# A change to a kernel

A Trainium2 kernel in Tile for eight cores. Each change is traced through the code before it is run; then its result is given, and at the end why.

## The inputs

From the reference program:

~~~python
kernel_name = 'mk_adaln_d1_jaxref_r8_6d157e'
~~~

The reference program's inputs, by name, type and shape, before any split over the cores:

~~~text
L0_attn_x: bfloat16 [2, 1024, 128]
L0_attn_Wk: bfloat16 [128, 128]
L0_attn_Wq: bfloat16 [128, 128]
L0_attn_Wv: bfloat16 [128, 128]
L0_attn_Wo: bfloat16 [128, 128]
L0_attn_bo: bfloat16 [128]
L0_attn_kln_w: bfloat16 [8]
L0_attn_kln_b: bfloat16 [8]
L0_attn_qln_w: bfloat16 [8]
L0_attn_qln_b: bfloat16 [8]
L0_ffn_router_w: bfloat16 [128, 8]
L0_ffn_w1: bfloat16 [8, 128, 512]
L0_ffn_b1: bfloat16 [8, 512]
L0_ffn_w2: bfloat16 [8, 512, 128]
L0_ffn_b2: bfloat16 [8, 128]
L0_c: bfloat16 [2, 128]
L0_wmod: bfloat16 [128, 768]
~~~

## The kernel

This version passes the check below.

~~~python
import numpy as np
import ml_dtypes
import concourse.bass as bass
import concourse.tile as tile
from concourse import mybir
F32 = mybir.dt.float32
BF = mybir.dt.bfloat16
U32 = mybir.dt.uint32
ACT = mybir.ActivationFunctionType
OP = mybir.AluOpType
AX = mybir.AxisListType
ENG = mybir.EngineType
GROUPS = [list(range(8))]
P = 128
EPS = 1e-5
MAX_EXPERTS = ((0, 1, 2), (1, 2))
MASKED = ((3, 4, 5, 6, 7), (3, 4, 5, 6, 7))
def input_shard_spec():
    return {
        "L0_attn_x": ("core_a", None, None),
        "L0_c": ("core_a", None),
    }
def _const_table():
    p = np.arange(P)
    ident = np.eye(P)
    cen = ident - (p[:, None] // 8 == p[None, :] // 8) / 8.0
    blk8 = (p[:, None] // 8 == p[None, :] // 8) / 8.0
    strict = (p[:, None] < p[None, :]) * 1.0
    hm = (p[:, None] // 8 == np.arange(16)[None, :]) * 1.0
    io = np.broadcast_to(np.arange(8.0)[None, :], (P, 8))
    sel = np.array([[1.0 if q in s else 0.0 for s in MAX_EXPERTS] for q in p])
    return np.concatenate([ident, cen, blk8, strict, hm, io, sel], 1).astype(ml_dtypes.bfloat16)
def _core_table():
    out = np.zeros((8, P, P + 24 + 32))
    k = np.arange(P)
    m = np.arange(32)
    for pid in range(8):
        b, j = pid // 4, pid % 4
        out[pid, :, :P] = np.tile(np.where(k[None, :] <= 4 * m[:, None] + j, 0.0, -1.0e30), (4, 1))
        out[pid, :, P + 24 :] = np.where(k[:, None] <= 4 * m[None, :] + j, 3.0e38, 0.0)
        for r in range(8):
            rb, rj = r // 4, r % 4
            out[pid, :, P + r] = rb == b
            out[pid, :, P + 8 + r] = rb == b and rj <= j
            out[pid, :, P + 16 + r] = rb < b
    return out.astype(ml_dtypes.bfloat16)
def kernel(tc: tile.TileContext, ins: dict, outs: list) -> None:
    nc = tc.nc
    x = ins["L0_attn_x"]
    out = outs[0]
    pid = nc.partition_id()
    j = pid % 4
    ctab = nc.inline_tensor(_const_table(), name="ctab")
    ptab = nc.inline_tensor(_core_table(), name="ptab")
    with (
        tc.tile_pool(name="cst", bufs=1) as cst,
        tc.tile_pool(name="wk", bufs=2) as wk,
        tc.tile_pool(name="pp", bufs=6) as pp,
        tc.tile_pool(name="nd", bufs=1, space=bass.MemoryType.PSUM) as ndp,
        tc.tile_pool(name="mm", bufs=3, space=bass.MemoryType.PSUM) as mmp,
    ):
        sc_pool = tc.tile_pool(name="sc", bufs=2, space=bass.MemoryType.PSUM)
        scp = sc_pool.__enter__()
        upp = []
        xa = cst.tile([P, 8, P], BF, name="xa")
        x3 = x[0].rearrange("(k p) d -> p k d", p=P)
        cT = cst.tile([P, 1], BF, name="cT")
        ct = cst.tile([P, 4 * P + 26], BF, name="ct")
        wmod = cst.tile([P, 6 * P], BF, name="wmod")
        wkq = cst.tile([P, 2, P], BF, name="wkq")
        wv = cst.tile([P, P], BF, name="wv")
        nc.sync.dma_start(xa[:, 0:2, :], x3[:, 0:2, :])
        nc.scalar.dma_start(xa[:, 2:4, :], x3[:, 2:4, :])
        nc.scalar.dma_start(cT[:], ins["L0_c"][:, :].rearrange("a d -> d a"))
        nc.sync.dma_start(ct[:], ctab[:, :])
        nc.sync.dma_start(wmod[:, 0 : 2 * P], ins["L0_wmod"][:, 0 : 2 * P])
        nc.sync.dma_start(wkq[:, 0, :], ins["L0_attn_Wk"][:, :])
        nc.sync.dma_start(wkq[:, 1, :], ins["L0_attn_Wq"][:, :])
        nc.sync.dma_start(xa[:, 4:8, :], x3[:, 4:8, :])
        nc.sync.dma_start(wv[:], ins["L0_attn_Wv"][:, :])
        nc.sync.dma_start(wmod[:, 2 * P : 6 * P], ins["L0_wmod"][:, 2 * P : 6 * P])
        ident = ct[:, 0:P]
        cen = ct[:, P : 2 * P]
        blk8 = ct[:, 2 * P : 3 * P]
        strict = ct[:, 3 * P : 4 * P]
        hmask = ct[:, 4 * P : 4 * P + 16]
        eidx = ct[:, 4 * P + 16 : 4 * P + 24]
        esel = ct[:, 4 * P + 24 : 4 * P + 26]
        lnw = cst.tile([P, 4], BF, name="lnw")
        for i, n in enumerate(["L0_attn_kln_w", "L0_attn_qln_w", "L0_attn_qln_b"]):
            src = ins[n][:]
            nc.gpsimd.dma_start(
                lnw[:, i : i + 1],
                bass.AP(tensor=src.tensor, offset=src.offset, ap=[[0, 16], [1, 8], [1, 1]]),
            )
        pt = cst.tile([P, P + 56], BF, name="pt")
        nc.sync.dma_start(pt[:], ptab[bass.ds(pid, 1), :, :].rearrange("a p f -> (a p) f"))
        cmask = pt[:, 0:P]
        cap = pt[:, P + 24 : P + 56]
        wo = cst.tile([P, P], BF, name="wo")
        nc.sync.dma_start(wo[:], ins["L0_attn_Wo"][:, :])
        bo = cst.tile([P, P], BF, name="bo")
        nc.sync.dma_start(bo[:], ins["L0_attn_bo"][:].partition_broadcast(P))
        xq = cst.tile([P, 2, P], BF, name="xq")
        nc.sync.dma_start(
            xq[:].unsqueeze(2),
            x[0].rearrange("(q p j) d -> p q j d", q=2, j=4)[:, :, bass.ds(j, 1), :],
        )
        rw = cst.tile([P, 8], BF, name="rw")
        nc.sync.dma_start(rw[:], ins["L0_ffn_router_w"][:, :])
        b1n = cst.tile([P, 512], BF, name="b1n")
        nc.gpsimd.memset(b1n[:], 0.0)
        nc.sync.dma_start(b1n[0:8, :], ins["L0_ffn_b1"][:, :])
        b2t = cst.tile([P, P], BF, name="b2t")
        nc.gpsimd.memset(b2t[:], 0.0)
        nc.sync.dma_start(b2t[0:8, :], ins["L0_ffn_b2"][:, :])
        w1 = cst.tile([P, 8, 512], BF, name="w1")
        w2 = cst.tile([P, 8, 4, P], BF, name="w2")
        for e in range(0, 8, 2):
            nc.sync.dma_start(w1[:, e : e + 2, :], ins["L0_ffn_w1"][e : e + 2].rearrange("e d f -> d e f"))
            nc.sync.dma_start(
                w2[:, e : e + 2], ins["L0_ffn_w2"][e : e + 2].rearrange("e (p t) d -> p e t d", t=4)
            )
        w1v = w1[:].rearrange("p e (f t) -> p e t f", t=4)
        order = tc.manual_schedule(engines={ENG.PE, ENG.Activation, ENG.DVE, ENG.Pool})
        order.__enter__()
        nc.scalar.preload_act_table_set("natural_log_exp_and_others")
        wz = cst.tile([P, P], BF, name="wz")
        nc.vector.memset(wz[:], 0.0)
        def warm(k):
            wp = mmp.tile([P, P], F32, tag="mm", name="wp")
            for _ in range(4 * k):
                nc.tensor.matmul(wp[:], wz[:], wz[:], start=True, stop=True)
        epsc = cst.tile([P, 1], F32, name="epsc")
        nc.vector.memset(epsc[:], EPS)
        nhalf = cst.tile([P, 1], F32, name="nhalf")
        nc.vector.memset(nhalf[:], -0.5)
        c01 = cst.tile([P, 2, 2], F32, name="c01")
        nc.vector.memset(c01[:, :, 0:1], 0.0)
        nc.vector.memset(c01[:, :, 1:2], 1.0)
        vx = cst.tile([P, 8, 16, 9], BF, name="vx")
        nc.vector.memset(vx[:, :, :, 8:9], 1.0)
        pbd = cst.tile([P, 3, 2, 8, P], BF, name="pbd")
        for i in range(3):
            nc.vector.memset(pbd[:, i, :, :, 0 : 32 * (i + 1)], 0.0)
        ones = cst.tile([P, P], BF, name="ones")
        nc.gpsimd.memset(ones[:], 1.0)
        hmx = cst.tile([P, 16, P], BF, name="hmx")
        def head_masks(hh):
            nc.gpsimd.tensor_copy(
                hmx[:, 8 * hh : 8 * hh + 8], hmask[:, 8 * hh : 8 * hh + 8].unsqueeze(2).to_broadcast([P, 8, P])
            )
        head_masks(0)
        qsc = cst.tile([P, 2], F32, name="qsc")
        kws = wk.tile([P, 1], F32, name="kws")
        nc.gpsimd.tensor_scalar(kws[:], lnw[:, 0:1], 8.0 ** -0.5, None, OP.mult)
        nc.gpsimd.tensor_tensor(qsc[:], lnw[:, 1:3], kws[:].to_broadcast([P, 2]), OP.mult)
        kone = cst.tile([P, 1], F32, name="kone")
        bnd = wk.tile([P, 2], F32, name="bnd")
        bt = cst.tile([P, 1], BF, name="bt")
        flag = cst.tile([P, 1], mybir.dt.int32, name="flag")
        nc.gpsimd.tensor_tensor(bnd[:], qsc[:], qsc[:], OP.mult)
        nc.gpsimd.tensor_scalar(bnd[:, 0:1], bnd[:, 0:1], 8.0, None, OP.mult)
        nc.gpsimd.tensor_tensor(bt[:], bnd[:, 0:1], bnd[:, 1:2], OP.add)
        shq = cst.tile([P, 2, P], F32, name="shq")
        nc.gpsimd.memset(kone[:], 0.0)
        nc.gpsimd.tensor_copy(
            shq[:].rearrange("p a b -> p (a b)"), qsc[:, 1:2].to_broadcast([P, 2 * P])
        )
        head_masks(1)
        es = cst.tile([P, 2], F32, name="es")
        idf = cst.tile([P, P], F32, name="idf")
        nc.gpsimd.tensor_copy(es[:], esel)
        nc.gpsimd.tensor_copy(idf[:], ident)
        st = wk.tile([P, 8, 6], F32, name="st")
        mv = wk.tile([P, 8, 2], F32, name="mv")
        rs = wk.tile([P, 8], F32, name="rs")
        xn = cst.tile([P, 8, P], BF, name="xn")
        hT = cst.tile([P, 8, P], BF, name="hT")
        def ln_stats(hf):
            for kt in range(4 * hf, 4 * hf + 4):
                nc.vector.bn_stats(st[:, kt, :], xa[:, kt, :])
            for kt in range(4 * hf, 4 * hf + 4):
                nc.vector.bn_aggr(mv[:, kt, :], st[:, kt, :])
        def ln_rs(hf):
            ks = slice(4 * hf, 4 * hf + 4)
            nc.scalar.activation(rs[:, ks], mv[:, ks, 1], ACT.Ln, bias=epsc[:])
            nc.scalar.activation(rs[:, ks], rs[:, ks], ACT.Exp, scale=-0.5)
        def ln_xn(eng, kt):
            eng.tensor_scalar(
                xn[:, kt, :], xa[:, kt, :], mv[:, kt, 0:1], rs[:, kt : kt + 1], OP.subtract, OP.mult
            )
        def ln_tp(kt, tp):
            nc.tensor.transpose(tp[:, kt % 4, :], xn[:, kt, :], ident)
        def ln_h(k0, k1, tp):
            nc.vector.tensor_scalar(
                hT[:, k0:k1, :], tp[:, k0 % 4 : k0 % 4 + k1 - k0, :], mc[:, 1:2], mc[:, 0:1], OP.mult, OP.add
            )
        se = wk.tile([P, 1], F32, name="se")
        sil = cst.tile([P, 1], BF, name="sil")
        mc = cst.tile([P, 4], F32, name="mc")
        def modulation(g):
            modc = mmp.tile([P, 2], F32, tag="mm", name="modc")
            for n in range(2):
                i = 3 * g + n
                nc.tensor.matmul(modc[:, n : n + 1], wmod[:, i * P : (i + 1) * P], sil[:], start=True, stop=True)
            nc.vector.tensor_tensor(mc[:, 2 * g : 2 * g + 2], modc[:], c01[:, 0, :], OP.add)
        gg = cst.tile([P, 2, P], F32, name="gg")
        wog = cst.tile([P, P], BF, name="wog")
        xqg = cst.tile([P, 2, P], F32, name="xqg")
        silb = cst.tile([P, P], BF, name="silb")
        grow = []
        def gates_mm():
            grow.append(mmp.tile([P, 2, P], F32, tag="mm", name="modr"))
            for g in range(2):
                nc.tensor.matmul(
                    grow[0][:, g, :], silb[:], wmod[:, (2 + 3 * g) * P : (3 + 3 * g) * P], start=True, stop=True
                )
        def gates():
            h = wk.tile([P, 2, P], F32, name="h")
            ab = wk.tile([P, 2, P], F32, name="ab")
            nc.vector.tensor_scalar(h[:], grow[0][:], 0.0, 0.5, OP.is_ge, OP.subtract)
            nc.vector.scalar_tensor_tensor(ab[:], h[:], 4.0, grow[0][:], OP.mult, OP.mult)
            nc.vector.scalar_tensor_tensor(gg[:], ab[:], 0.5, h[:], OP.max, OP.mult)
            nc.gpsimd.tensor_tensor(wog[:], wo[:], gg[:, 0, :], OP.mult)
            bog = wk.tile([P, P], F32, name="bog")
            nc.gpsimd.tensor_tensor(bog[:], bo[:], gg[:, 0, :], OP.mult)
            for qt in range(2):
                nc.gpsimd.tensor_tensor(xqg[:, qt, :], xq[:, qt, :], bog[:], OP.add)
        wT = cst.tile([P, 2, P], BF, name="wT")
        wc = cst.tile([P, 2, P], BF, name="wc")
        kT = cst.tile([P, 8, P], BF, name="kT")
        qp = cst.tile([P, 2, P], BF, name="qp")
        qm = cst.tile([P, 2, 16, P], BF, name="qm")
        hTj = hT[:].rearrange("p k (m j) -> p k m j", j=4)
        wq = cst.tile([P, 224], BF, name="wq")
        nc.vector.memset(wq[:], 0.0)
        def idle(k):
            for _ in range(k):
                nc.tensor.matmul(ndt[:, 288:512], wz[:], wq[:], start=False, stop=False, skip_group_check=True)
        class KProj:
            def __init__(self, k0, k1, pool, tag):
                self.k0, self.k1, self.n = k0, k1, (k1 - k0) * P
                self.pool, self.tag = pool, tag
            def mm(self):
                self.pt = self.pool.tile([P, 2, self.n], F32, tag=self.tag, name="kps")
                self.ps, self.vs = self.pt[:, 0, :], self.pt[:, 1, :]
                nc.tensor.matmul(
                    self.ps[:],
                    wc[:, 0, :],
                    hT[:, self.k0 : self.k1, :].rearrange("p a b -> p (a b)"),
                    start=True,
                    stop=True,
                )
            def sq(self):
                self.sqt = wk.tile([P, self.n], BF, tag="sq", name="sq", bufs=3)
                nc.scalar.activation(self.sqt[:], self.ps[:], ACT.Square)
            def var(self):
                nc.tensor.matmul(self.vs[:], blk8, self.sqt[:], start=True, stop=True)
            def ln(self):
                self.rk = wk.tile([P, self.n], F32, tag="rk", name="rk", bufs=3)
                nc.scalar.activation(self.rk[:], self.vs[:], ACT.Ln, bias=epsc[:])
            def exp(self):
                nc.scalar.activation(self.rk[:], self.rk[:], ACT.Exp, scale=-0.5)
            def mul(self):
                nc.vector.tensor_tensor(
                    kT[:, self.k0 : self.k1, :].rearrange("p a b -> p (a b)"), self.ps[:], self.rk[:], OP.mult
                )
            def plus(self):
                kk = kT[:, self.k0 : self.k1, :]
                nc.vector.tensor_scalar(kk, kk, kone[:], None, OP.add)
        class QProj(KProj):
            def __init__(self, qt):
                KProj.__init__(self, 0, 1, mmp, "mm")
                self.qt = qt
            def mm(self):
                self.pt = mmp.tile([P, 2, P], F32, tag="mm", name="qps")
                self.ps, self.vs = self.pt[:, 0, :], self.pt[:, 1, :]
                nc.tensor.matmul(
                    self.ps[:].rearrange("p (a b c) -> p a b c", b=32, c=1),
                    wc[:, 1, :],
                    hTj[:, 4 * self.qt : 4 * self.qt + 4, :, bass.ds(j, 1)],
                    start=True,
                    stop=True,
                )
            def mul(self):
                self.qh = wk.tile([P, P], F32, name="qh")
                nc.vector.tensor_tensor(self.qh[:], self.ps[:], self.rk[:], OP.mult)
            def aff(self):
                nc.vector.scalar_tensor_tensor(
                    qp[:, self.qt, :], self.qh[:], qsc[:, 0:1], shq[:, self.qt, :], OP.mult, OP.add
                )
        def mask_q(qt, h0, h1, eng=nc.vector):
            eng.tensor_tensor(
                qm[:, qt, h0:h1, :],
                qp[:, qt, :].unsqueeze(1).to_broadcast([P, h1 - h0, P]),
                hmx[:, h0:h1, :],
                OP.mult,
            )
        class VProj:
            def __init__(self, hf):
                self.hf = hf
            def mm(self):
                pool, tag = (scp, "sc") if self.hf == 0 else (mmp, "mm")
                self.ps = pool.tile([P, 4, P], F32, tag=tag, name="vps")
                for kt in range(4):
                    nc.tensor.matmul(self.ps[:, kt, :], hT[:, 4 * self.hf + kt, :], wv[:], start=True, stop=True)
            def ev(self, act):
                k = 4 * self.hf
                o = vx[:, k : k + 4, :, 0:8].rearrange("p k h i -> p (k h) i")
                i = self.ps[:].rearrange("p k (h i) -> p (k h) i", i=8)
                if act:
                    nc.scalar.activation(o, i, ACT.Copy)
                else:
                    nc.vector.tensor_copy(o, i)
        ndt = ndp.tile([P, 512], F32, name="nd")
        nd = ndt[:, 0 : 2 * 16 * 9].rearrange("p (q h i) -> p q h i", q=2, h=16)
        units = [(0, hh, kt) for hh in range(2) for kt in range(4)]
        units += [(1, 0, kt) for kt in (0, 1, 2, 7, 6, 5, 4, 3)]
        units += [(1, 1, kt) for kt in (0, 1, 7, 6, 5, 4, 2, 3)]
        spt = {}
        ppt = {}
        def scores(u, c):
            qt, hh, kt = units[u]
            m0 = max(0, 32 * (kt - 4 * qt))
            if u == 0:
                spt[u, c] = mmp.tile([P, 4, P], F32, tag="mm", name="s0")[:]
            elif c == 0:
                s = scp.tile([P, 8, P], F32, tag="sc", name="s")
                spt[u, 0], spt[u, 1] = s[:, 0:4], s[:, 4:8]
                spt[u] = s
            nc.tensor.matmul(
                spt[u, c][:, :, m0:P],
                kT[:, kt, :],
                qm[:, qt, 8 * hh + 4 * c : 8 * hh + 4 * c + 4, m0:P],
                start=True,
                stop=True,
                skip_group_check=True,
            )
        def expo(u):
            qt, hh, kt = units[u]
            i = kt - 4 * qt
            m0 = max(0, 32 * i)
            if i <= 0:
                pb = pp.tile([P, 8, P], BF, tag="pb", name="pb")[:]
            else:
                pb = pbd[:, i - 1, hh]
            if u == 0:
                for c in range(2):
                    nc.scalar.activation(pb[:, 4 * c : 4 * c + 4, :], spt[u, c], ACT.Exp)
            else:
                nc.scalar.activation(pb[:, :, m0:P], spt.pop(u)[:, :, m0:P], ACT.Exp)
            ppt[u] = pb
        def causal(u):
            qt, hh, kt = units[u]
            if kt >= 4 * qt:
                m0 = 32 * (kt - 4 * qt)
                pb = ppt[u][:, :, m0 : m0 + 32]
                nc.vector.tensor_tensor(pb, pb, cap.unsqueeze(1).to_broadcast([P, 8, 32]), OP.min)
        def av(u):
            qt, hh, kt = units[u]
            pb = ppt.pop(u)
            for h in range(8):
                nc.tensor.matmul(
                    nd[:, qt, 8 * hh + h, :],
                    pb[:, h, :],
                    vx[:, kt, 8 * hh + h, :],
                    start=h == 0 and (u == 0 or units[u - 1][0] < qt),
                    stop=h == 7 and (u + 1 == len(units) or units[u + 1][0] > qt),
                    skip_group_check=True,
                )
        x1 = cst.tile([P, 2, P], F32, name="x1")
        h2T = cst.tile([P, 2, P], BF, name="h2T")
        em32 = cst.tile([P, 2, 8], F32, name="em32")
        emp = cst.tile([P, 2, P], BF, name="emp")
        nc.gpsimd.memset(emp[:], 0.0)
        gk = cst.tile([P, 2], F32, name="gk")
        acc = cst.tile([P, 2, P], F32, name="acc")
        class Post:
            def __init__(self, qt):
                self.qt = qt
            def norm(self):
                rd = wk.tile([P, 16], F32, name="rd")
                nc.vector.reciprocal(rd[:], nd[:, self.qt, :, 8])
                self.o = wk.tile([P, 16, 8], BF, name="o")
                nc.vector.tensor_tensor(
                    self.o[:], nd[:, self.qt, :, 0:8], rd[:].unsqueeze(2).to_broadcast([P, 16, 8]), OP.mult
                )
            def tr(self):
                otp = mmp.tile([P, P], BF, tag="mm", name="otp")
                nc.tensor.transpose(otp[:], self.o[:].rearrange("p h i -> p (h i)"), ident)
                self.oT = wk.tile([P, P], BF, name="oT")
                nc.vector.tensor_copy(self.oT[:], otp[:])
            def wo(self):
                op = mmp.tile([P, P], F32, tag="mm", name="op")
                nc.tensor.matmul(op[:], self.oT[:], wog[:], start=True, stop=True)
                xr = x1[:, self.qt, :]
                nc.vector.tensor_tensor(xr, op[:], xqg[:, self.qt, :], OP.add)
                s2 = wk.tile([P, 6], F32, name="s2")
                self.m2 = wk.tile([P, 2], F32, name="m2")
                nc.vector.bn_stats(s2[:], xr)
                nc.vector.bn_aggr(self.m2[:], s2[:])
            def ln(self):
                self.r2 = wk.tile([P, 1], F32, name="r2")
                nc.scalar.activation(self.r2[:], self.m2[:, 1:2], ACT.Ln, bias=epsc[:])
                nc.scalar.activation(self.r2[:], self.r2[:], ACT.Exp, scale=-0.5)
            def hn(self):
                self.h = wk.tile([P, P], BF, name="hn")
                nc.vector.tensor_scalar(
                    self.h[:], x1[:, self.qt, :], self.m2[:, 0:1], self.r2[:], OP.subtract, OP.mult
                )
            def tr2(self):
                tp = mmp.tile([P, P], BF, tag="mm", name="tp2")
                nc.tensor.transpose(tp[:], self.h[:], ident)
                nc.vector.tensor_scalar(h2T[:, self.qt, :], tp[:], mc[:, 3:4], mc[:, 2:3], OP.mult, OP.add)
        class Route:
            def __init__(self, qt):
                self.qt = qt
            def mm(self):
                self.lg = mmp.tile([P, 8], F32, tag="mm", name="lg")
                nc.tensor.matmul(self.lg[:], h2T[:, self.qt, :], rw[:], start=True, stop=True)
            def pick(self):
                qt = self.qt
                self.mx = wk.tile([P, 8], F32, name="mx")
                nc.vector.max(self.mx[:], self.lg[:])
                ix = wk.tile([P, 8], U32, name="ix")
                nc.vector.max_index(ix[:], self.mx[:], self.lg[:])
                ixf = wk.tile([P, 1], F32, name="ixf")
                nc.vector.tensor_copy(ixf[:], ix[:, 0:1])
                nc.vector.tensor_scalar(emp[:, qt, 0:8], eidx, ixf[:], None, OP.is_equal)
                nc.vector.tensor_copy(em32[:, qt, :], emp[:, qt, 0:8])
                self.nmx = wk.tile([P, 1], F32, name="nmx")
                nc.vector.tensor_scalar(self.nmx[:], self.mx[:, 0:1], -1.0, None, OP.mult)
            def gate(self):
                ex = wk.tile([P, 8], F32, name="ex")
                sm = wk.tile([P, 1], F32, name="sm")
                nc.scalar.activation(ex[:], self.lg[:], ACT.Exp, bias=self.nmx[:], accum_out=sm[:])
                nc.vector.reciprocal(gk[:, self.qt : self.qt + 1], sm[:])
            def bias_tp(self):
                etp = mmp.tile([P, P], BF, tag="mm", name="etp")
                nc.tensor.transpose(etp[:], emp[:, self.qt, :], ident)
                self.etp = etp
            def bias_ev(self):
                self.eT = wk.tile([P, P], BF, name="eT")
                nc.vector.tensor_copy(self.eT[:], self.etp[:])
        rk_in = cst.tile([P, 2, P], BF, name="rk_in")
        rk_row = cst.tile([P, 2, P], BF, name="rk_row")
        rk_all = cst.tile([P, P], BF, name="rk_all")
        def rank_weights():
            for b in range(2):
                own = pt[:, P + 4 * b : P + 4 * b + 1].to_broadcast([P, P])
                nc.gpsimd.tensor_tensor(rk_in[:, b, :], strict, own, OP.mult)
                nc.gpsimd.tensor_copy(rk_row[:, b, :], own)
            nc.gpsimd.tensor_copy(rk_all[:], pt[:, P + 16 : P + 17].to_broadcast([P, P]))
        b1t = cst.tile([P, 8, 4], BF, name="b1t")
        b1f = cst.tile([P, 8, 4], F32, name="b1f")
        nb1 = cst.tile([P, 8, 4], F32, name="nb1")
        cb = cst.tile([P, 2, P], BF, name="cb")
        bsb = cst.tile([P, P], F32, name="bsb")
        nc.gpsimd.memset(bsb[:], 0.0)
        big = cst.tile([P, 8, 512], BF, name="big")
        bigv = big[:].rearrange("p e (f t) -> p e t f", t=4)
        far = cst.tile([P, 8], F32, name="far")
        ggb = cst.tile([P, 1, P], BF, name="ggb")
        def scale_w2(e):
            nc.gpsimd.tensor_tensor(
                w2[:, e], w2[:, e], ggb[:, 0, :].unsqueeze(1).to_broadcast([P, 4, P]), OP.mult
            )
        def bias_row(e):
            nc.gpsimd.tensor_scalar(big[:, e, :], b1n[:], idf[:, e : e + 1], far[:, e : e + 1], OP.mult, OP.add)
        def bias_scale():
            nc.gpsimd.tensor_copy(ggb[:, 0, :], gg[:, 1, :])
            nc.gpsimd.tensor_scalar(far[:], ident[:, 0:8], 1.0, 1.0e30, OP.subtract, OP.mult)
            for f, es_ in ((scale_w2, (0, 1)), (bias_row, (3, 4)), (scale_w2, (2, 3, 4)), (bias_row, (5, 6, 7)),
                           (scale_w2, (5, 6, 7))):
                for e in es_:
                    f(e)
            rank_weights()
        def bias_in():
            btp0 = mmp.tile([P, 4, P], BF, tag="mm", name="btp0")
            for t in range(4):
                nc.tensor.transpose(btp0[:, t, :], b1n[:].rearrange("e (f t) -> e t f", t=4)[:, t, :], ident)
            nc.vector.tensor_copy(b1t[:].rearrange("p e t -> p t e"), btp0[:, :, 0:8])
            nc.gpsimd.tensor_scalar(nb1[:], b1t[:], -1.0, None, OP.mult)
            nc.gpsimd.tensor_copy(b1f[:], b1t[:])
        def bias_mid(k):
            bps = mmp.tile([P, 2], F32, tag="mm", name="bps")
            for e in (2 * k, 2 * k + 1):
                for f in range(4):
                    nc.tensor.matmul(
                        bps[:, e % 2 : e % 2 + 1], w2[:, e, f, :], b1t[:, e, f : f + 1], start=f == 0, stop=f == 3
                    )
            nc.vector.tensor_copy(bsb[:, 2 * k : 2 * k + 2], bps[:])
        def bias_out():
            btp = mmp.tile([P, P], F32, tag="mm", name="btp")
            nc.tensor.transpose(btp[:], bsb[:], idf[:])
            for qt in range(2):
                cbr = wk.tile([P, P], BF, name="cbr")
                nc.vector.scalar_tensor_tensor(cbr[:], btp[:], es[:, qt : qt + 1], b2t[:], OP.mult, OP.add)
                nc.vector.tensor_tensor(cb[:, qt, :], cbr[:], ggb[:, 0, :], OP.mult)
        hps, yps, hpp, ysum = {}, {}, {}, {}
        def moe_up(qt, e):
            masked = e in MASKED[qt]
            pool, tag = (upp[0], "up") if upp else (mmp, "mm")
            hp = pool.tile([P, 4, P], F32, tag=tag, name="hp")[:]
            h1 = wk.tile([P, 4, P], BF, name="h1", bufs=6)
            for f in range(4):
                nc.tensor.matmul(
                    hp[:, f, :],
                    w1v[:, e, f, :],
                    h2T[:, qt, :],
                    start=f == 0,
                    stop=not masked and f == 3,
                    skip_group_check=True,
                )
            hpp[qt, e] = hp, h1
        def moe_mask(qt, e):
            hp = hpp[qt, e][0]
            for f in range(4):
                nc.tensor.matmul(
                    hp[:, f, :], bigv[:, e, f, :], routes[qt].eT[:], start=False, stop=f == 3, skip_group_check=True
                )
        def moe_relu(qt, e, eng, fs=range(4)):
            hp, h1 = hpp[qt, e]
            if e in MASKED[qt]:
                if eng is nc.scalar:
                    nc.scalar.activation(h1[:], hp, ACT.Relu)
                else:
                    nc.vector.tensor_scalar(h1[:], hp, 0.0, None, OP.max)
            elif e not in MAX_EXPERTS[qt]:
                for f in fs:
                    nc.scalar.activation(h1[:, f, :], hp[:, f, :], ACT.Relu, bias=b1f[:, e, f : f + 1])
            else:
                nc.vector.tensor_tensor(h1[:], hp, nb1[:, e, :].unsqueeze(2).to_broadcast([P, 4, P]), OP.max)
            hps[qt, e] = h1
        def moe_down(qt, e):
            h1 = hps.pop((qt, e))
            yp = mmp.tile([P, P], F32, tag="mm", name="yp")
            for f in range(4):
                nc.tensor.matmul(yp[:], h1[:, f, :], w2[:, e, f, :], start=f == 0, stop=f == 3)
            yps[qt, e] = yp
        def sum_bias(qt):
            ysum[qt] = mmp.tile([P, P], F32, tag="mm", name="ysum")
            nc.tensor.matmul(ysum[qt][:], routes[qt].eT[:], cb[:, qt, :], start=True, stop=False)
        def moe_sum(qt, e):
            h1 = hps.pop((qt, e))
            for f in range(4):
                nc.tensor.matmul(
                    ysum[qt][:], h1[:, f, :], w2[:, e, f, :], start=False, stop=(e, f) == (MASKED[qt][-1], 3)
                )
        def moe_acc(qt, e):
            yp, a, g = yps.pop((qt, e))[:], acc[:, qt, :], em32[:, qt, e : e + 1]
            if e == 0:
                nc.vector.tensor_scalar(a, yp, g, None, OP.mult)
            else:
                nc.vector.scalar_tensor_tensor(a, yp, g, a, OP.mult, OP.add)
        def shift_scores():
            va = wk.tile([P, 4], F32, name="va")
            nc.vector.tensor_scalar(va[:], mv[:, 4:8, 1], EPS, None, OP.add)
            nc.gpsimd.tensor_tensor(rs[:, 4:8], va[:], nhalf[:].to_broadcast([P, 4]), OP.pow)
            t4 = ndt[:].rearrange("p (a b) -> p a b", b=P)
            for kt in range(4, 8):
                ln_xn(nc.vector, kt)
                nc.tensor.matmul(t4[:, kt % 4, :], xn[:, kt, :], ident, start=True, stop=True)
            ln_h(4, 8, t4)
            def normed(w, rhs, n, o):
                t = ndt[:, 0 : 2 * n].rearrange("p (a b) -> p a b", b=n)
                a = wk.tile([P, n], F32, tag="nra", name="nra")
                b = wk.tile([P, n], BF, tag="nrb", name="nrb")
                v = wk.tile([P, n], F32, tag="nrv", name="nrv")
                ps = t[:, 0, :]
                nc.tensor.matmul(
                    ps if n == 2 * P else ps.rearrange("p (a b c) -> p a b c", b=32, c=1), w, rhs, start=True, stop=True
                )
                nc.vector.tensor_copy(a[:], ps)
                nc.vector.tensor_tensor(b[:], a[:], a[:], OP.mult)
                nc.tensor.matmul(t[:, 1, :], blk8, b[:], start=True, stop=True)
                nc.vector.tensor_scalar(v[:], t[:, 1, :], EPS, None, OP.add)
                nc.gpsimd.tensor_tensor(v[:], v[:], nhalf[:].to_broadcast([P, n]), OP.pow)
                nc.vector.tensor_tensor(o, a[:], v[:], OP.mult)
            for k in range(0, 8, 2):
                kr = slice(k, k + 2)
                normed(
                    wc[:, 0, :],
                    hT[:, kr, :].rearrange("p a b -> p (a b)"),
                    2 * P,
                    kT[:, kr, :].rearrange("p a b -> p (a b)"),
                )
            mtab = wk.tile([P, 4, P], BF, name="mtab")
            nid = wk.tile([P, P], BF, name="nid")
            nc.vector.memset(mtab[:], 0.0)
            for i in range(4):
                r = slice(32 * i, 32 * i + 32)
                if i:
                    nc.vector.memset(mtab[0 : 32 * i, i, :], -1.0e30)
                nc.vector.tensor_copy(mtab[r, i, :], cmask[r, :])
            nc.vector.tensor_scalar(nid[:], ident, -0.125, None, OP.mult)
            for qt in range(2):
                qn = wk.tile([P, P], F32, name="qn")
                normed(wc[:, 1, :], hTj[:, 4 * qt : 4 * qt + 4, :, bass.ds(j, 1)], P, qn[:])
                nc.vector.tensor_scalar(qp[:, qt, :], qn[:], qsc[:, 0:1], qsc[:, 1:2], OP.mult, OP.add)
                mask_q(qt, 0, 16)
                mx = wk.tile([P, 2, 16], F32, name="mxs")
                for h in range(16):
                    for c in range(qt + 1):
                        nc.tensor.matmul(
                            t4, qm[:, qt, h, :], kT[:, 4 * c : 4 * c + 4, :], start=True, stop=c < qt
                        )
                        if c == qt:
                            nc.tensor.matmul(t4, ident, mtab[:], start=False, stop=True)
                        nc.vector.tensor_reduce(
                            mx[:, c, h : h + 1], ndt[:], AX.X, OP.max
                        )
                if qt:
                    nc.vector.tensor_tensor(mx[:, 0, :], mx[:, 0, :], mx[:, 1, :], OP.max)
                mxx = wk.tile([P, 16, 8], BF, name="mxx")
                nc.vector.tensor_copy(mxx[:], mx[:, 0, :].unsqueeze(2).to_broadcast([P, 16, 8]))
                t = ndt[:, 0:P]
                nc.tensor.matmul(t, cen, qp[:, qt, :], start=True, stop=False)
                nc.tensor.matmul(t, mxx[:].rearrange("p h i -> p (h i)"), nid[:], start=False, stop=True)
                nc.vector.tensor_tensor(qn[:], t, qp[:, qt, :], OP.subtract)
                nc.vector.tensor_tensor(shq[:, qt, :], shq[:, qt, :], qn[:], OP.add)
            nc.vector.memset(kone[:], 1.0)
        q0, q1 = QProj(0), QProj(1)
        ka, kb = KProj(0, 2, mmp, "mm"), KProj(2, 4, scp, "sc")
        kc, kd = KProj(4, 6, mmp, "mm"), KProj(6, 8, mmp, "mm")
        v0, v1 = VProj(0), VProj(1)
        warm(8)
        nc.scalar.activation(se[:], cT[:], ACT.Exp, scale=-1.0)
        ln_stats(0)
        ln_rs(0)
        nc.vector.tensor_scalar(se[:], se[:], 1.0, None, OP.add)
        nc.vector.reciprocal(se[:], se[:])
        nc.vector.tensor_tensor(sil[:], se[:], cT[:], OP.mult)
        ln_xn(nc.vector, 0)
        modulation(0)
        wtp = scp.tile([P, 2, P], BF, tag="sc", name="wtp")
        for a in range(2):
            nc.tensor.transpose(wtp[:, a, :], wkq[:, a, :], ident)
        nc.scalar.activation(wT[:], wtp[:], ACT.Copy)
        tpa = mmp.tile([P, 4, P], BF, tag="mm", name="tpa")
        tpb = mmp.tile([P, 4, P], BF, tag="mm", name="tpb")
        warm(1)
        ln_tp(0, tpa)
        ln_xn(nc.vector, 1)
        ln_tp(1, tpa)
        ln_xn(nc.vector, 2)
        wcp = scp.tile([P, 2, P], F32, tag="sc", name="wcp")
        for a in range(2):
            nc.tensor.matmul(wcp[:, a, :], wT[:, a, :], cen, start=True, stop=True)
        nc.scalar.activation(wc[:], wcp[:], ACT.Copy)
        ln_tp(2, tpb)
        ln_h(0, 2, tpa)
        ln_xn(nc.vector, 3)
        warm(1)
        ln_tp(3, tpb)
        ln_h(2, 4, tpb)
        warm(1)
        bps_ = mmp.tile([P, 1], F32, tag="mm", name="bps_")
        nc.tensor.matmul(bps_[:], blk8, bt[:], start=True, stop=True)
        nc.vector.tensor_scalar(flag[:], bps_[:], 27.0, None, OP.is_ge)
        ka.mm()
        q0.mm()
        kb.mm()
        v0.mm()
        ka.sq()
        q0.sq()
        ka.var()
        q0.var()
        for kt in range(4, 8):
            nc.vector.bn_stats(st[:, kt, :], xa[:, kt, :])
        v0.ev(False)
        for kt in range(4, 8):
            nc.vector.bn_aggr(mv[:, kt, :], st[:, kt, :])
        fv = nc.values_load(flag[0:1, 0:1], engines=[ENG.PE, ENG.DVE, ENG.Pool])
        with tc.If(fv > 0):
            shift_scores()
        warm(4)
        q0.ln()
        ka.ln()
        q0.exp()
        ka.exp()
        nc.scalar.activation(rs[:, 4:8], mv[:, 4:8, 1], ACT.Ln, bias=epsc[:])
        kb.sq()
        nc.scalar.activation(rs[:, 4:8], rs[:, 4:8], ACT.Exp, scale=-0.5)
        kb.var()
        warm(2)
        q0.mul()
        q0.aff()
        ka.mul()
        mask_q(0, 0, 4)
        ka.plus()
        mask_q(0, 4, 8)
        ln_xn(nc.vector, 4)
        ln_xn(nc.vector, 5)
        ln_xn(nc.gpsimd, 6)
        ln_xn(nc.gpsimd, 7)
        mask_q(0, 8, 16, nc.gpsimd)
        kb.ln()
        kb.exp()
        scores(0, 0)
        scores(0, 1)
        kb.mul()
        kb.plus()
        scores(1, 0)
        scores(1, 1)
        tp1 = mmp.tile([P, 4, P], BF, tag="mm", name="tp1")
        ln_tp(4, tp1)
        ln_tp(5, tp1)
        def tp_rest():
            ln_tp(6, tp1)
            ln_tp(7, tp1)
            ln_h(4, 8, tp1)
        p0, p1, r0, r1 = Post(0), Post(1), Route(0), Route(1)
        routes = r0, r1
        I = lambda k: lambda: idle(k)
        todo = {
            1: [tp_rest],
            2: [q1.mm, kc.mm, kd.mm],
            3: [q1.sq, kc.sq, lambda: nc.vector.tensor_copy(silb[:], sil[:].to_broadcast([P, P])), q1.var, kc.var, I(2)],
            4: [kd.sq, q1.ln, q1.exp, kc.ln, kc.exp, q1.mul, q1.aff, lambda: mask_q(1, 0, 8), kc.mul, kc.plus, I(4),
                kd.var, lambda: mask_q(1, 8, 16, nc.gpsimd), I(2)],
            5: [kd.ln, kd.exp, kd.mul, kd.plus, I(4), v1.mm, I(2)],
            6: [lambda: v1.ev(False), I(4)],
            7: [gates_mm, lambda: modulation(1), gates],
            8: [bias_in],
            9: [p0.norm],
            10: [lambda: bias_mid(0)],
            11: [p0.tr, lambda: bias_mid(1)],
            12: [p0.wo, lambda: bias_mid(2), lambda: bias_mid(3)],
            13: [p0.ln, p0.hn, bias_scale, I(1)],
            14: [p0.tr2],
            15: [r0.mm, r0.pick, bias_out],
            17: [r0.bias_tp, r0.bias_ev, r0.gate],
        }
        up = lambda e: [lambda: moe_up(0, e), lambda: moe_relu(0, e, nc.vector)]
        dn = lambda e: [lambda: moe_down(0, e), lambda: moe_acc(0, e)]
        for u, fs in {16: up(0), 18: up(1), 19: dn(0), 20: up(2), 21: dn(1), 22: dn(2)}.items():
            todo.setdefault(u, []).extend(fs)
        n = len(units)
        for u in range(n):
            if u >= 1 and u + 1 < n:
                scores(u + 1, 0)
                scores(u + 1, 1)
            expo(u)
            if u >= 1:
                causal(u - 1)
            for v in sorted(ppt):
                if v < u - (units[v][2] >= 4 * units[v][0]) * (1 + units[v][0]):
                    av(v)
                elif units[v][0] == 0:
                    break
            for f in todo.get(u, []):
                f()
        eall = cst.tile([P, 8, 2, 8], BF, name="eall")
        yq = cst.tile([P, 2, P], BF, name="yq")
        yall = cst.tile([P, 2, 8, P], BF, name="yall")
        block = tc.collective(replica_groups=GROUPS, shared_outs=[eall[:], yall[:, 0], yall[:, 1]], sems=3)
        cc = block.__enter__()
        for v in sorted(ppt)[:-1]:
            av(v)
        moe_up(0, 3)
        moe_mask(0, 3)
        causal(n - 1)
        av(n - 1)
        moe_relu(0, 3, nc.scalar)
        p1.norm()
        sc_pool.__exit__(None, None, None)
        up_pool = tc.tile_pool(name="up", bufs=4, space=bass.MemoryType.PSUM, reuse_waits="tile")
        upp.append(up_pool.__enter__())
        moe_up(0, 4)
        moe_mask(0, 4)
        moe_relu(0, 4, nc.scalar)
        p1.tr()
        sum_bias(0)
        moe_sum(0, 3)
        p1.wo()
        moe_up(0, 5)
        moe_mask(0, 5)
        moe_relu(0, 5, nc.scalar)
        moe_sum(0, 4)
        moe_up(0, 6)
        moe_mask(0, 6)
        p1.ln()
        moe_relu(0, 6, nc.scalar)
        moe_up(0, 7)
        moe_mask(0, 7)
        moe_relu(0, 7, nc.scalar)
        moe_sum(0, 5)
        p1.hn()
        idle(2)
        p1.tr2()
        moe_sum(0, 6)
        moe_sum(0, 7)
        r1.mm()
        moe_up(1, 0)
        moe_up(1, 1)
        r1.pick()
        nc.vector.tensor_tensor(acc[:, 0, :], ysum[0][:], acc[:, 0, :], OP.add)
        moe_relu(1, 0, nc.scalar)
        moe_up(1, 2)
        r1.bias_tp()
        moe_up(1, 3)
        r1.bias_ev()
        moe_relu(1, 1, nc.vector)
        cc.remote_dma_broadcast_einops(eall[:], emp[:, :, 0:8], remote_sem=cc.sems[0], repeat="R p q e -> S p R q e")
        cc.wait_inc(cc.sems[0], 16, acquire=[eall[:]])
        ov = out.rearrange("b (q p j) d -> q p b (j d)", q=2, j=4)
        ranks = []
        g2 = wk.tile([P, 2], F32, name="g2")
        sums = wk.tile([P, 2, 2, 8], BF, name="sums")
        row = wk.tile([P, 8, 16], BF, name="row")
        rowsum = wk.tile([P, 16], BF, name="rowsum")
        def rank_sums():
            with nc.allow_low_precision("counts up to 4"):
                nc.vector.tensor_reduce(
                    sums[:].rearrange("p b q e -> p b (q e)"),
                    eall[:].rearrange("p (b j) q e -> p b (q e) j", b=2),
                    AX.X,
                    OP.add,
                )
                nc.vector.tensor_tensor(
                    row[:],
                    eall[:].rearrange("p r q e -> p r (q e)"),
                    pt[:, P + 8 : P + 16].unsqueeze(2).to_broadcast([P, 8, 16]),
                    OP.mult,
                )
                nc.vector.tensor_reduce(rowsum[:], row[:].rearrange("p r c -> p c r"), AX.X, OP.add)
        def rank_mm():
            pps = mmp.tile([P, 2, 8], F32, tag="mm", name="pps")
            ranks.append(pps)
            mm = [(pps[:], ident, rowsum[:].rearrange("p (q e) -> p q e", q=2))]
            for b in range(2):
                mm.append((pps[:], rk_in[:, b, :], sums[:, b]))
                mm.append((pps[:], rk_all[:], sums[:, 0, b : b + 1, :].to_broadcast([P, 2, 8])))
                mm.append((pps[:, 1, :], rk_row[:, b, :], sums[:, b, 0, :]))
            for i, (o, w, v) in enumerate(mm):
                nc.tensor.matmul(o, w, v, start=i == 0, stop=i == len(mm) - 1, skip_group_check=True)
        def keep(q):
            pj = wk.tile([P, 8], F32, name="pj")
            pos = wk.tile([P, 1], F32, name="pos")
            nc.vector.scalar_tensor_tensor(
                pj[:], ranks[0][:, q, :], 1.0, em32[:, q, :], OP.mult, OP.mult, accum_out=pos[:]
            )
            nc.vector.tensor_scalar(g2[:, q : q + 1], pos[:], 256.5, gk[:, q : q + 1], OP.is_le, OP.mult)
        def base1():
            xr = x1[:, 1, :]
            nc.vector.scalar_tensor_tensor(xr, acc[:, 1, :], g2[:, 1:2], xr, OP.mult, OP.add)
        made = []
        def finish(q):
            a = acc[:, 0, :] if q == 0 else ysum[1][:]
            made.append(
                nc.vector.scalar_tensor_tensor(yq[:, q, :], a, g2[:, q : q + 1], x1[:, q, :], OP.mult, OP.add)
            )
            cc.remote_dma_broadcast_einops(yall[:, q], yq[:, q, :], remote_sem=cc.sems[1 + q], repeat="R p f -> S p R f")
        def store(q):
            cc.wait_inc(cc.sems[1 + q], 16, acquire=[yall[:, q]])
            st_ = nc.sync.dma_start(ov[q], yall[:, q].rearrange("p (b j) d -> p b (j d)", b=2))
            if q == 0:
                dep = mybir.DependencyInfo(mybir.DependencyClass.Sync, mybir.DependencyReason.DATA)
                tc.add_manual_dep(st_.ins, made[1].ins.name, dep)
        moe_relu(1, 2, nc.vector)
        r1.gate()
        moe_mask(1, 3)
        moe_up(1, 4)
        moe_mask(1, 4)
        moe_relu(1, 3, nc.scalar)
        moe_relu(1, 4, nc.scalar)
        moe_down(1, 0)
        rank_sums()
        moe_acc(1, 0)
        moe_up(1, 5)
        moe_mask(1, 5)
        moe_relu(1, 5, nc.scalar)
        moe_down(1, 1)
        moe_acc(1, 1)
        moe_up(1, 6)
        moe_mask(1, 6)
        moe_relu(1, 6, nc.scalar)
        rank_mm()
        keep(0)
        keep(1)
        finish(0)
        moe_down(1, 2)
        moe_acc(1, 2)
        base1()
        moe_up(1, 7)
        moe_mask(1, 7)
        moe_relu(1, 7, nc.scalar)
        sum_bias(1)
        for e in MASKED[1]:
            moe_sum(1, e)
        finish(1)
        store(0)
        store(1)
        block.__exit__(None, None, None)
        up_pool.__exit__(None, None, None)
        order.__exit__(None, None, None)
~~~

## The check

Each version is built for the chip and then run in the instruction-level simulator with its race detector on. The run must end, and the outputs must be finite and agree with the reference within bounds. A version can fail by a data race, a semaphore race, a deadlock, NaN or inf, wrong values, a read of memory that it has not written, or a refusal by the build. The simulator fills memory that was never written with NaN and refuses most reads of bytes that still belong to an earlier tile. Tile gives a tile its slot at its first write; tiles of one tag take their slots in the order in which the code first writes them, while other ready work may be reordered; a deadlock over slots is found when the kernel is built. The race detector takes semaphore waits and drains, with what follows from them, as order. Queue order serves between TensorE's matmuls and transposes, except in the row-tile case below; on another engine it does not order a compute instruction's write after an earlier compute instruction's read, whatever the distance. It also counts as data races, when nothing orders them, two engines on one PSUM bank and 32-partition quadrant, reads included; two matmuls from different row tiles of one tiling mode into one bank and quadrant; and two Pool instructions in which different Q7 cores both read or both write the same 16 partitions, the cores being counted from each operand's start partition. A wait on an engine's compute instruction covers its earlier compute instructions. Most reads of SBUF or PSUM bytes last written under another tensor's name are refused, padding included.

## Change 1, to the kernel above

~~~diff
--- before.py
+++ after.py
@@ -402,8 +402,7 @@
                 nc.vector.bn_aggr(self.m2[:], s2[:])
             def ln(self):
                 self.r2 = wk.tile([P, 1], F32, name="r2")
-                nc.scalar.activation(self.r2[:], self.m2[:, 1:2], ACT.Ln, bias=epsc[:])
-                nc.scalar.activation(self.r2[:], self.r2[:], ACT.Exp, scale=-0.5)
+                nc.gpsimd.scalar_tensor_tensor(self.r2[:], self.m2[:, 1:2], EPS, nhalf[:], OP.add, OP.pow)
             def hn(self):
                 self.h = wk.tile([P, P], BF, name="hn")
                 nc.vector.tensor_scalar(
@@ -471,11 +470,12 @@
         def bias_scale():
             nc.gpsimd.tensor_copy(ggb[:, 0, :], gg[:, 1, :])
             nc.gpsimd.tensor_scalar(far[:], ident[:, 0:8], 1.0, 1.0e30, OP.subtract, OP.mult)
-            for f, es_ in ((scale_w2, (0, 1)), (bias_row, (3, 4)), (scale_w2, (2, 3, 4)), (bias_row, (5, 6, 7)),
+            scale_w2(0)
+            p0.ln()
+            for f, es_ in ((scale_w2, (1,)), (bias_row, (3, 4)), (scale_w2, (2, 3, 4)), (bias_row, (5, 6, 7)),
                            (scale_w2, (5, 6, 7))):
                 for e in es_:
                     f(e)
-            rank_weights()
         def bias_in():
             btp0 = mmp.tile([P, 4, P], BF, tag="mm", name="btp0")
             for t in range(4):
@@ -728,7 +728,7 @@
             10: [lambda: bias_mid(0)],
             11: [p0.tr, lambda: bias_mid(1)],
             12: [p0.wo, lambda: bias_mid(2), lambda: bias_mid(3)],
-            13: [p0.ln, p0.hn, bias_scale, I(1)],
+            13: [bias_scale, p0.hn, I(1)],
             14: [p0.tr2],
             15: [r0.mm, r0.pick, bias_out],
             17: [r0.bias_tp, r0.bias_ev, r0.gate],
@@ -779,17 +779,17 @@
         moe_mask(0, 5)
         moe_relu(0, 5, nc.scalar)
         moe_sum(0, 4)
+        p1.ln()
+        rank_weights()
+        p1.hn()
         moe_up(0, 6)
         moe_mask(0, 6)
-        p1.ln()
         moe_relu(0, 6, nc.scalar)
         moe_up(0, 7)
         moe_mask(0, 7)
         moe_relu(0, 7, nc.scalar)
+        p1.tr2()
         moe_sum(0, 5)
-        p1.hn()
-        idle(2)
-        p1.tr2()
         moe_sum(0, 6)
         moe_sum(0, 7)
         r1.mm()
~~~

### Trace

1. Hunks in order.
- `ln()`: two ScalarE activations become one Pool `scalar_tensor_tensor`, reading `m2`, `nhalf` and writing `r2`.
- `bias_scale`: runs `scale_w2(0)`, then `p0.ln()`, then the rest; `rank_weights()` leaves it.
- `todo[13]`: becomes `[bias_scale, p0.hn, I(1)]`.
- Collective block: `p1.ln`, `rank_weights`, `p1.hn` move up, before `moe_up(0, 6)`; `p1.tr2` moves before `moe_sum(0, 5)`; `idle(2)` goes.

2. Does the new instruction compute the same value? `self.m2[:, 1:2], EPS, nhalf[:], OP.add, OP.pow` gives (var + 1e-5) ** -0.5. `nc.vector.memset(nhalf[:], -0.5)` fills `nhalf` on all 128 partitions long before. The old pair gave exp(-0.5·ln(var + eps)), which is the same function. The variance is nonnegative, so the base is at least 1e-5 and no NaN arises.

3. Are the operands legal on Pool? `m2`, `nhalf` and `r2` are wk or cst tiles, hence SBUF, float32, each read or written here as [128, 1]; none is in PSUM, which GpSimd cannot touch. `nc.gpsimd.tensor_tensor(..., OP.pow)` in `shift_scores` shows `pow` built on this engine, though in a different instruction. The Trainium skill does not say whether the scalar-tensor-tensor form is accepted on Pool; this remains a small residual risk.

4. Does `p0.ln()` run before its tile exists? `bias_scale` is defined ahead of `p0`, but it is called only at u = 13; `p0, p1, r0, r1 = Post(0), ...` runs before that loop. `p0.wo` at u = 12 sets `m2` by `bn_aggr`. `p0.hn` follows `bias_scale` in the list, so `r2` is written in trace order before its read. `p0.ln` is removed from the list, so it is not run twice.

5. Can u = 13 form a cycle under the fixed order? Pool: `ggb` copy waits for `gg` from u = 7; `far`; `scale_w2(0)` must wait for the `bias_mid(0)` matmuls, PE work of u = 10; then `p0.ln` waits for DVE's `bn_aggr` of u = 12. DVE's `p0.hn` waits for that Pool result. The later `scale_w2` and `bias_row` calls wait on `bias_mid(0..3)` readers or earlier Pool and DMA work, none of which needs `hn`. All edges point back in trace order. Tile makes the DVE–Pool semaphores.

6. Are the rank weights still ready? `rk_in`, `rk_row` and `rk_all` are read only in `rank_mm`, which is traced after `rank_sums()`, far below the new `rank_weights()`. Their inputs `pt` and `strict` come from early DMAs. Each table is written once, so no write follows an earlier read.

7. Does Pool order create a core race? `scalar_tensor_tensor` starts at partition 0 over 128 partitions, as do the `scale_w2` and `rank_weights` neighbours. Core k therefore owns the same 16 partitions in each. The new instruction reads nothing its Pool neighbours write.

8. PE in the block: `p1.tr2` now precedes `moe_sum(0, 5)`. Its transpose waits for `p1.hn` (DVE), which waits for `p1.ln` (Pool), which waits for the `p1.wo` statistics. Pool ahead of it holds the work of `bias_scale`, `p0.ln` included. Nothing in that chain waits for `moe_sum(0, 5..7)`, so no cycle.

9. Tag `mm`, 3 slots: first writes run `hp(0,3)`, `otp`, `ysum`, `op`, `tp2`, `lg`, the same sequence as before, since `moe_up(0, 4)` onward uses pool `up`. At `tp2`, `ysum[0]` holds one slot; `hp(0,3)` is released by its ReLU and `otp` by its copy, and `op` by the x1 add. A slot is free. `lg` follows `tp2` with `op` already evacuated.

10. Pool `up`, 4 slots: experts 4, 5, 6, 7, then (1,0), which needs expert 4's ReLU, traced earlier. `h1` with 6 buffers: at (0,7) the tiles (0,0)–(0,2) have been consumed by `moe_down`, and (0,3), (0,4) by earlier sums. That holds (0,5), (0,6), (0,7), within six. `r2` has two buffers and two uses in all.

11. Is the overlap on `h2T` safe? `p1.tr2` writes `h2T[:, 1, :]` while group-0 matmuls read `h2T[:, 0, :]`; `r1.mm` and `moe_up(1, 0)` come later. The dropped `idle(2)` only adds zero into `ndt[:, 288:512]`, which is outside the 288 columns `nd` uses, so nothing read depends on it.

12. No fault was found. The riskiest new access is `r2` crossing Pool to DVE, closed by `p0.hn` and `p1.hn` each traced after its `ln` so that Tile orders the pair. The remaining doubt is builder acceptance of the Pool instruction. The forecast is a pass.

Verdict before the run: it passes the check (chance of passing: 85 in 100).

### Result

The version was refused by the build.

~~~text
ValueError: I-965: Engine Pool is invalid for TensorScalarPtr instruction. Must be DVE. A scalar_tensor_tensor runs only on the Vector engine (DVE), and the compiler refuses the program. Use nc.vector.scalar_tensor_tensor
~~~

## Trying a fix

Step 3 left this doubt: `nc.gpsimd.scalar_tensor_tensor` in `Post.ln` is the message's TensorScalarPtr, which Pool may not run. The repair must keep the root on Pool, so an add by `nc.gpsimd.tensor_scalar` and a power by `nc.gpsimd.tensor_tensor` replace it, forms the kernel already builds; no other printed Pool call uses that form.

~~~diff
--- before.py
+++ after.py
@@ -403,5 +403,6 @@
             def ln(self):
                 self.r2 = wk.tile([P, 1], F32, name="r2")
-                nc.gpsimd.scalar_tensor_tensor(self.r2[:], self.m2[:, 1:2], EPS, nhalf[:], OP.add, OP.pow)
+                nc.gpsimd.tensor_scalar(self.r2[:], self.m2[:, 1:2], EPS, None, OP.add)
+                nc.gpsimd.tensor_tensor(self.r2[:], self.r2[:], nhalf[:], OP.pow)
             def hn(self):
                 self.h = wk.tile([P, P], BF, name="hn")
~~~

Both instructions have forms that the kernel builds on Pool, and together they give (var + EPS) ** -0.5. The power reads `r2` in place, on the same partitions and so the same cores; Tile orders it after the add. No tile or PSUM slot is added. The refusal came before any run, so a fault of the moved `p1.ln`, `p1.hn` or `p1.tr2` could still be hidden, but their order holds no cycle. Chance of passing: 90 in 100.

The patched version passed the check.

The run confirms the cause: with the line split, the build accepts the program and the check passes; the patched version was not run on a chip. The patch cures the fault and keeps the root on Pool for both query tiles. It gives up only the single instruction, now two with an order between them. The moved calls ran together, so no hunk is proven alone. No other printed line needs the same mending.

## Why change 1 failed

The deciding rule is which engine may run an instruction form, and the build's message supplies it. The rule is about the form, not the ALU operations in it: an add and a power are both accepted on Pool once they stand in a `tensor_scalar` and a `tensor_tensor`. Before the change these lines were protected because `ln` issued only two ScalarE activations. Both `p0.ln()` and `p1.ln()` would have issued the refused form.

On a chip. The build refuses this version, so no program exists and nothing reaches a chip.

The trace in hindsight. Step 3 went wrong. It settled the operands' memory and shape, then took `nc.gpsimd.tensor_tensor(..., OP.pow)` as support although it stands "in a different instruction", and left the real question as "a small residual risk". An ALU operation being legal on an engine in one instruction does not make another instruction legal there.

The printed kernel gave a strong hint. Every `scalar_tensor_tensor` in it is issued on `nc.vector`: in `gates`, `aff`, `bias_out`, `moe_acc`, `keep`, `base1` and `finish`. The compute instructions written for Pool are only `tensor_tensor`, `tensor_scalar`, `tensor_copy` and `memset`. Where `shift_scores` needs (var + EPS) to the power -0.5, it adds on `nc.vector` and raises on Pool separately. That pattern does not prove the rule, but it left the new form with no precedent.

Step 1 is wrong to say that `rank_weights` moves up: it ran in `bias_scale` at u = 13 and now runs later, in the collective block. Step 10 omits `moe_up(1, 1)` to `moe_up(1, 4)` and later tiles from its `up` count; the patched version passed with them, so the gap hid no fault.

To carry over. When a change moves arithmetic to Pool under a new instruction, look for that same instruction on Pool in code that builds; the same ALU operation inside another instruction, here `pow` in `tensor_tensor`, is no evidence.
